# A change to a kernel

A Trainium2 kernel in raw Bass for eight cores. Each change is traced through the code before it is run; then its result is given, and at the end why.

## The inputs

From the reference program:

~~~python
kernel_name = 'mk_metaformer_d1_conv_nchw384_898b98'
~~~

The reference program's inputs, by name, type and shape, before any split over the cores:

~~~text
x: float32 [4, 384, 64, 64]
L0_conv_ln_w: float32 [96]
L0_conv_ln_b: float32 [96]
L0_conv_w_qkv: float32 [128, 96]
L0_conv_bn1_g: float32 [128]
L0_conv_bn1_b: float32 [128]
L0_conv_bn1_m: float32 [128]
L0_conv_bn1_v: float32 [128]
L0_conv_w_proj: float32 [384, 384]
L0_conv_bn2_g: float32 [384]
L0_conv_bn2_b: float32 [384]
L0_conv_bn2_m: float32 [384]
L0_conv_bn2_v: float32 [384]
L0_ffn_c_fc_1: float32 [1536, 32]
L0_ffn_c_fc_2: float32 [1, 12]
L0_ffn_c_proj_1: float32 [32, 1536]
L0_ffn_c_proj_2: float32 [12, 1]
~~~

## The kernel

This version passes the check below. Parts that the changes do not touch are left out, as marked.

~~~python
from contextlib import ExitStack
from itertools import chain
import numpy as np
import concourse.bass as bass
from concourse import mybir
F32, F16, BF16 = mybir.dt.float32, mybir.dt.float16, mybir.dt.bfloat16
ALU = mybir.AluOpType
ACT = mybir.ActivationFunctionType
AX = mybir.AxisListType
ds = bass.ds
B, C, H, W = 4, 384, 64, 64
N = H * W
CORES = 8
SHARES = CORES // B
OWN = N // SHARES
P = 128
PD, QK = 96, 16
QKV = 2 * QK + PD
KT = C // P
CH = 512
NCH = N // CH
NG = OWN // CH
TPC = CH // P
SKIP = C - PD
NT = N // P
DFF, DR, DB = 1536, 32, 12
JT = DFF // P
NSTK = 6 * QK
NROW = NSTK + 3
VP = 2 * PD + 2
VN = 2 * PD + 1
KPU = 2
NU = NT // KPU
UW = KPU * CH
RING = 4
LN_IN_EPS, LN_ATTN_EPS, LN_FFN_EPS, BN_EPS = 1e-6, 1e-5, 1e-5, 1e-5
F16_TOP = 2.0 ** 14
SKIP_SCALE = 2.0 ** 9
U_SCALE = 2.0 ** 9
W_TOP = 2.0 ** 12
TINY = 1e-30
SCALE = QK ** -0.5
EXP_SHIFT = 10 / SCALE
POOL_LOW = tuple(i for i in range(NU) if i not in (2, 7, 12))
DVE_HIGH = (2, 7)
DVE_LOW = tuple(i for i in range(NU) if i not in POOL_LOW)
ACT_HIGH = tuple(i for i in range(NU) if i not in DVE_HIGH)
NMX = TPC * NCH
LEAD = 3
SKIP_AT = (1, 3, 4, 7)
assert len(SKIP_AT) == NG
MAX_AT = [2, 0, 3, 3, 2, 2, 0, 3, 3, 3, 1, 0, 3, 3, 2, 2]
MAX_ROWS_AT = 11
FINISH_AT = (3, 5, 8, 13, 14)
LAST_FINISH_AT = (3, 5, 8, 10, 11)
assert len(FINISH_AT) == TPC + 1
MAX_EARLY = sum(MAX_AT[MAX_ROWS_AT:])
assert sum(MAX_AT) == NMX
N_QKV_LOADS, N_LOADS = 4, 14
TERMS = 3 * KT
PRODUCTS_AHEAD = (6, 6, 6, 0)
PRODUCTS_AT = [5] * 6 + [2] * 2 + [5, 5, 4, 3] + [2] * 6 + [3] * 6 + [3] * 3
assert sum(PRODUCTS_AHEAD) + sum(PRODUCTS_AT) == (NG - 1) * TPC * TERMS
DOWN_AFTER, Z_COPY_AFTER, Z_TURN_AFTER, LAST_TURN_AT = 6, 15, 19, (8, 10, 11)
EARLY_TURNS = {0: (0, 0, 5), 1: (0, 1, 4), 2: (0, 2, 5), 3: (1, 0, 4), 4: (1, 1, 5), 5: (1, 2, 4)}
EARLY_PRODUCTS, PRODUCTS_FROM = 6, 6
EARLY_OUT = (8, 9, 11, 12)
NORMALISE_AT, SPLIT_AT = 13, 15
WP_SCALED_AT, WP_HIGH_AT, WP_LOW_AT = (0, 4), (0, 8), (2, 13)
FC_HIGH_AT, FC_LOW_AT, FOLD_AT, SHIFT_AT = (1, 6), (2, 15), (3, 2), (3, 5)
MXC = NMX + 2
UP_BANKS = (0, 1, 2)
Z_BANK = 3
TILE_BANKS = (4, 5, 7)
TURN_BANK = 6
Z_AT = CH // 2
RESULTS_POOL = ((0, 1, 2, 3), (0, 1, 2, 3), (), (3,))
RESULTS_DVE = ((), (), (0, 1, 2, 3), (0, 1, 2))
LAST_STORES = (0, 3, 1, 2)
FIRST_MAX_BANKS = (4, 5, 6)
ROW_BANK, SET_UP_BANK = 3, 7
def first_max_bank(c, t):
    return FIRST_MAX_BANKS[(c * TPC + t) % len(FIRST_MAX_BANKS)]
def tile_bank(q, t):
    return TILE_BANKS[t % 2] if q == 0 else TILE_BANKS[((q - 1) * TPC + t) % len(TILE_BANKS)]
def u_bank(q):
    return Z_BANK if q == 0 else TURN_BANK
def max_tiles_at(i):
    first = sum(MAX_AT[MAX_ROWS_AT:i]) if i >= MAX_ROWS_AT else MAX_EARLY + sum(MAX_AT[:i])
    return range(first, first + MAX_AT[i])
def build(nc, A):
    ctx = ExitStack()
    with ctx:
        def sb(name, shape, dt=F32):
            return ctx.enter_context(nc.sbuf_tensor(name, shape, dt))
        def sem(name):
            return ctx.enter_context(nc.semaphore(name))
# ... lines 98 to 104 left out
        bias_qkv = sb("bias_qkv", [P, QKV])
# ... lines 106 to 120 left out
        ks = sb("ks", [P, N], BF16)
        qs = sb("qs", [P, OWN], BF16)
        vs = sb("vs", [P, NT, VP], F16)
        xm_hi = sb("xm_hi", [P, NG * TPC, C], F16)
        xm_lo = sb("xm_lo", [P, NG * TPC, C], F16)
        xtok = sb("xtok", [P, NCH, TPC, C])
        wide = sb("wide", [P, N])
# ... lines 128 to 133 left out
        p32 = pool32[:, 0:RING * UW].rearrange("p (r n) -> p r n", r=RING)
        p_hi = pool32[:, 4096:6144].bitcast(F16).rearrange("p (r n) -> p r n", r=RING)
        p_lo = pool32[:, 6144:8192].bitcast(F16).rearrange("p (r n) -> p r n", r=RING)
# ... lines 137 to 139 left out
        qkvf = sb("qkvf", [P, 2, TPC, QKV])
# ... lines 141 to 148 left out
        skip_s = sb("skip_s", [P, 2, TPC])
        skip_b = sb("skip_b", [P, 2, TPC])
        mxp = sb("mxp", [P, TPC, NCH])
        nm = sb("nm", [P, TPC])
        nmr = sb("nmr", [P, TPC])
        nms = sb("nms", [P, TPC, 3], BF16)
        acs = sb("acs", [P, TPC, VP])
        attn = sb("attn", [P, TPC, PD])
        rsum = sb("rsum", [P, TPC])
        cst = sb("cst", [P, 2, TPC, 6])
        cmv = sb("cmv", [P, 2, TPC, 2])
# ... lines 160 to 180 left out
        ps = ctx.enter_context(nc.psum_tensor("ps", [P, 8, 512], F32))
        def bank16(b, dt):
            return ps[:, b, :].bitcast(dt)
        w_loaded = sem("w_loaded")
        set_dve = sem("set_dve")
        set_pe = sem("set_pe")
        set_pool = sem("set_pool")
# ... lines 188 to 221 left out
        v_lo = sem("v_lo")
        st_ready = sem("st_ready")
        exp_done = sem("exp_done")
        high_act = sem("high_act")
        high_dve = sem("high_dve")
        low_dve = sem("low_dve")
        low_pool = sem("low_pool")
        pv_done = sem("pv_done")
        mx_ready = sem("mx_ready")
        mx_free = sem("mx_free")
        nm_step = sem("nm_step")
        acs_ready = sem("acs_ready")
        passed = sem("passed")
        post = sem("post")
        xt_ready = sem("xt_ready")
# ... lines 237 to 289 left out
        def _(pe):
            mm = pe.matmul
            def set_up_qkv():
                pe.wait_ge(w1_ready, 1)
                pe.transpose(ps[0:PD, SET_UP_BANK, 0:P], w1, ident[:, :])
                mm(ps[:, ROW_BANK, 0:P], ones[:, :], diag[:, :], start=True, stop=True).then_inc(set_pe, 1)
            def set_up_scales():
                pe.wait_ge(tau_ready, 1)
                for k in range(KT):
                    mm(ps[:, ROW_BANK, k * P:(k + 1) * P], ones[:, :], diag_bn[:, k, :], start=True, stop=True)
                mm(ps[0:PD, SET_UP_BANK, 0:1], ident[:, 2 * QK:], sc[:, 3:4], start=True, stop=True)
                pe.transpose(ps[0:4, SET_UP_BANK, 8:8 + P], tops[:, :], ident[:, :]).then_inc(set_pe, 1)
            def set_up_tops():
                pe.wait_ge(tops_ready, 1)
                mm(ps[:, SET_UP_BANK, 256:260], ones[0:4, :], diag_top, start=True, stop=True).then_inc(set_pe, 1)
# ... lines 305 to 325 left out
            def max_tile(gq, g, idx):
                t, c = divmod(idx, NCH)
                pe.wait_ge(mx_free, gq * MXC + idx + 1)
                mm(ps[:, 4 + idx % 2, :], qs[0:NSTK, ds(g * CH + t * P, P)], ks[0:NSTK, c * CH:(c + 1) * CH],
                   start=True, stop=True).then_inc(mx_ready, 1)
            def first_max_chunk(c):
                pe.wait_ge(stk_copied, c + 1)
                for t in range(TPC):
                    n = c * TPC + t
                    pe.wait_ge(mx_free, n + 3 - len(FIRST_MAX_BANKS))
                    mm(ps[:, first_max_bank(c, t), :], qs[0:NSTK, t * P:(t + 1) * P], ks[0:NSTK, ds(c * CH, CH)],
                       start=True, stop=True).then_inc(mx_ready, 1)
            def max_rows(gq):
                pe.wait_ge(mx_free, gq * MXC + NMX + 1)
                pe.wait_ge(nm_step, (gq + 1) * 6)
                for t in range(TPC):
                    last = pe.transpose(bank16(4, BF16)[0:3, t * P:(t + 1) * P], nms[:, t, :], ident_b[:, :])
                last.then_inc(mx_ready, 1)
            def scores(gq, g, i):
                n = gq * NU + i
                if i == 0:
                    pe.wait_ge(mx_free, (gq + 1) * MXC + 2)
                pe.wait_ge(exp_done, n + 1)
                for h in range(KPU):
                    kt = KPU * i + h
                    last = mm(ps[:, 2 * (i % 2) + h, :], ks[0:NROW, kt * P:(kt + 1) * P], qs[0:NROW, ds(g * CH, CH)],
                              start=True, stop=True)
                last.then_inc(st_ready, 1)
            def values(gq, i, between=None):
                if i in POOL_LOW:
                    pe.wait_ge(low_pool, (gq + 1) * len(POOL_LOW) + (POOL_LOW.index(i) + 1))
                else:
                    pe.wait_ge(low_dve, (gq + 1) * len(DVE_LOW) + (DVE_LOW.index(i) + 1))
                if i == 0 and gq >= 1:
                    pe.wait_ge(acs_ready, gq * 2)
                for h in range(KPU):
                    if h == 1 and between:
                        between()
                    kt = KPU * i + h
                    for t in range(TPC):
                        acc = ps[:, 6 + t // 2, (t % 2) * VP:(t % 2) * VP + VN]
                        at = h * CH + t * P
                        mm(acc, p_hi[:, i % RING, at:at + P], vs[:, kt, 0:VN],
                           start=(kt == 0 and t % 2 == 0), stop=False, skip_group_check=True)
                        last = mm(acc[:, 0:PD + 1], p_lo[:, i % RING, at:at + P], vs[:, kt, 0:PD + 1],
                                  start=False, stop=(kt == NT - 1), skip_group_check=True)
                last.then_inc(pv_done, 1)
            def group(gq, g, left):
                products = project(0)
                for i in range(NU):
                    tiles = list(max_tiles_at(i))
                    if left == 0 and i in EARLY_TURNS:
                        turn_input(*EARLY_TURNS[i])
                    def next_max():
                        if tiles and i < MAX_ROWS_AT and left >= 1:
                            max_tile(gq + 1, g + 1, tiles.pop(0))
                        if tiles and i > MAX_ROWS_AT and left >= 2:
                            max_tile(gq + 2, g + 2, tiles.pop(0))
                    next_max()
                    if i + LEAD < NU:
                        scores(gq, g, i + LEAD)
                    elif left >= 1:
                        scores(gq + 1, g + 1, i + LEAD - NU)
                    next_max()
                    if left == 0 and i == NU - 1:
                        pe.wait_ge(exp_done, NG * NU + 2)
                        for k in range(KT):
                            turn_input(2, k, UP_BANKS[k])
                    values(gq, i, next_max)
                    if left == 0 and i >= PRODUCTS_FROM:
                        for _ in range(EARLY_PRODUCTS):
                            next(products, None)
                    if i == MAX_ROWS_AT and left >= 1:
                        max_rows(gq + 1)
            def turn_input(q, k, bank):
                if k == 0:
                    pe.wait_ge(post, (q + 1) * 6)
                    pe.wait_ge(skip_lo, q + 1)
                if q <= 1 and q * KT + k >= 2:
                    pe.wait_ge(xt_copied, q * KT + k - 1)
                if q == NG - 1:
                    pe.wait_ge(acs_ready, NG * 2)
                    pe.wait_ge(xt_copied, q * KT + k)
                bk = bank16(bank, F16)
                for part, src in ((0, xm_hi), (1, xm_lo)):
                    for t in range(TPC):
                        last = pe.transpose(bk[:, part * CH + t * P:part * CH + (t + 1) * P],
                                            src[:, q * TPC + t, k * P:(k + 1) * P], ident_h[:, :])
                last.then_inc(xt_ready, 1)
            def project(q):
                terms = [(part, k, w) for k in range(KT) for part, w in ((0, wp_hi), (0, wp_lo), (1, wp_hi))]
                for t in range(TPC):
                    bk = ps[:, tile_bank(q, t), 0:C]
                    for n, (part, k, w) in enumerate(terms):
                        if n == 0:
                            pe.wait_ge(xt_copied, (q + 1) * KT)
                            if q == 0:
                                pe.wait_ge(wp_ready, 1)
                            if q == 0 and t < 2:
                                pe.wait_ge(xt_copied, 2 * KT)
                            elif q == 1 and t == 2:
                                pe.wait_ge(acs_ready, NG * 2)
                            elif q == 0 or q == 1 and t < 2:
                                pe.wait_ge(x1_ready, q * TPC + t - 1)
                            else:
                                pe.wait_ge(x1_ready, q * TPC + t + 1 - len(TILE_BANKS))
                        last = mm(bk, xc[q % 2][:, k, part, t * P:(t + 1) * P], w[:, k, :], start=(n == 0), stop=(n == TERMS - 1))
                        if n == TERMS - 1:
                            last.then_inc(y_ready, 1)
                        yield
# ... lines 436 to 468 left out
            def phase_c():
                products = chain(*(project(q) for q in range(1, NG)))
                for n in range(NG * JT + Z_TURN_AFTER - JT + 1):
                    q, j = divmod(n, JT)
                    if j == 0 and q < NG:
                        turn_u(q)
                        for _ in range(PRODUCTS_AHEAD[q]):
                            next(products)
                    if q < NG:
                        up(q, j)
                    if n in LAST_TURN_AT:
                        turn_input(NG - 1, LAST_TURN_AT.index(n), TURN_BANK)
                    if n < len(PRODUCTS_AT):
                        for _ in range(PRODUCTS_AT[n]):
                            next(products)
                    done, step = divmod(n - DOWN_AFTER, 4)
                    if step == 0 and 0 <= done < NG * JT // 4:
                        down(*divmod(done, JT // 4))
                    if n >= Z_TURN_AFTER and (n - Z_TURN_AFTER) % JT == 0:
                        turn_z((n - Z_TURN_AFTER) // JT)
# ... lines 489 to 513 left out
        def _(act):
# ... lines 515 to 575 left out
            def exponentials(gq, i):
                n = gq * NU + i
                scores = ps[:, 2 * (i % 2):2 * (i % 2) + 2, :]
                act.wait_ge(st_ready, n + 1)
                if i in ACT_HIGH:
                    act.wait_ge(pv_done, n + 1)
                    act.activation(p_hi[:, i % RING, :].rearrange("p (h n) -> p h n", h=KPU), scores, ACT.Exp,
                                   scale=SCALE).then_inc(high_act, 1)
                j = (i - RING) % NU
                if j in POOL_LOW:
                    act.wait_ge(low_pool, (gq + (1 if i >= RING else 0)) * len(POOL_LOW) + (POOL_LOW.index(j) + 1))
                else:
                    act.wait_ge(low_dve, (gq + (1 if i >= RING else 0)) * len(DVE_LOW) + (DVE_LOW.index(j) + 1))
                act.activation(p32[:, i % RING, :].rearrange("p (h n) -> p h n", h=KPU), scores, ACT.Exp,
                               scale=SCALE).then_inc(exp_done, 1)
            def group(g):
                for i in range(NU):
                    exponentials(g, i)
                    if (g, i) == WP_HIGH_AT:
                        act.wait_ge(wp_scaled, 1)
                        act.activation(wp_hi[:, :, :], wp_raw[:, :, :], ACT.Copy, scale=top[:, 5:6]).then_inc(wp_high, 1)
                    if (g, i) == FC_HIGH_AT:
                        act.activation(fc1[:, :], fc_raw[0:3 * DR, :], ACT.Copy, scale=top[0:3 * DR, 7:8]).then_inc(fc_high, 1)
            def gelu(q, j):
                n = q * JT + j
                act.wait_ge(h_ready, n + 1)
                if q >= 1 and j % 4 == 0:
                    act.wait_ge(down_done, (q - 1) * (JT // 4) + j // 4 + 1)
                act.activation(gel[:, j, :], ps[:, UP_BANKS[n % len(UP_BANKS)], :], ACT.Gelu, scale=gelu_scale[:, 0:1]).then_inc(g_ready, 1)
            def copy_z(q):
                act.wait_ge(down_done, (q + 1) * (JT // 4))
                if q >= 1:
                    act.wait_ge(zt_ready, q)
                act.activation(zs[:, :], ps[:, Z_BANK, :], ACT.Copy).then_inc(z_copied, 1)
            def copy_turned(q, k, bank):
                act.wait_ge(xt_ready, q * KT + k + 1)
                act.activation(xc[q % 2][:, k, :, :].rearrange("p a n -> p (a n)"), bank16(bank, F16),
                               ACT.Copy).then_inc(xt_copied, 1)
            def phase_c():
                for k in range(KT):
                    copy_turned(2, k, UP_BANKS[k])
                for n in range(NG * JT + Z_COPY_AFTER - JT + 1):
                    q, j = divmod(n, JT)
                    if q < NG:
                        gelu(q, j)
                    if n in LAST_TURN_AT:
                        copy_turned(NG - 1, LAST_TURN_AT.index(n), TURN_BANK)
                    if n >= Z_COPY_AFTER and (n - Z_COPY_AFTER) % JT == 0:
                        copy_z((n - Z_COPY_AFTER) // JT)
            def copy_row():
                act.wait_ge(set_pe, 2)
                act.activation(binv_row[:, :], ps[:, ROW_BANK, 0:C], ACT.Copy).then_inc(row_copied, 1)
# ... lines 628 to 647 left out
        def _(v):
# ... lines 649 to 652 left out
            def link(ins):
                steps[0] += 1
                ins.then_inc(set_dve, 1)
                v.wait_ge(set_dve, steps[0])
            def set_up_identities():
                link(v.tensor_copy(ident_h[:, :], ident[:, :]))
                link(v.tensor_copy(ident_b[:, :], ident[:, :]))
            link(v.memset(ones[:, :], 1.0))
            link(v.memset(expo[:, :], -0.5))
            link(v.memset(stk[:, :, :, NSTK:NROW], 1.0))
            link(v.memset(vs[:, :, PD:PD + 1], 1.0))
            def center_qkv():
                v.wait_ge(qkv_loaded, 16 * N_QKV_LOADS)
                link(v.tensor_scalar(bvar[:, 0:1], bn1[:, 3:4], BN_EPS, None, ALU.add))
                v.sem_inc(bn_var_ready, 1)
                v.tensor_tensor(w1, raw_qkv[:, :], ln[:, 0:PD], ALU.mult)
                link(v.tensor_tensor(junk, raw_qkv[:, :], ln[:, PD:], ALU.mult))
                v.tensor_reduce(sc[:, 1:2], w1, AX.X, ALU.add)
                link(v.tensor_reduce(sc[:, 0:1], junk, AX.X, ALU.add))
                v.tensor_scalar(sc[:, 1:2], sc[:, 1:2], 1.0 / PD, None, ALU.mult)
                link(v.tensor_tensor(sc[:, 0:1], sc[:, 0:1], bn1[:, 2:3], ALU.subtract))
                link(v.tensor_scalar(w1, w1, sc[:, 1:2], None, ALU.subtract))
                link(v.tensor_reduce(sc[:, 2:3], w1, AX.X, ALU.max, apply_absolute_value=True))
# ... lines 676 to 727 left out
            def late_set_up(at):
                if at == WP_SCALED_AT:
                    for k in range(KT):
                        last = v.scalar_tensor_tensor(wp_raw[:, k, :], wp_raw[:, k, :], col_scale[:, k:k + 1], binv_row[:, :],
                                                      ALU.mult, ALU.mult)
                    last.then_inc(wp_scaled, 1)
                if at == WP_LOW_AT:
                    v.wait_ge(wp_high, 1)
                    v.scalar_tensor_tensor(wp_lo[:, :, :], wp_raw[:, :, :], top[:, 5:6], wp_hi[:, :, :],
                                           ALU.mult, ALU.subtract).then_inc(wp_ready, 1)
                if at == FC_LOW_AT:
                    v.wait_ge(fc_high, 1)
                    v.scalar_tensor_tensor(fc1[DR:2 * DR, :], fc_raw[DR:2 * DR, :], top[DR:2 * DR, 7:8], fc1[DR:2 * DR, :],
                                           ALU.mult, ALU.subtract).then_inc(wp_ready, 1)
                if at == FOLD_AT:
                    link(v.tensor_reduce(sc[:, 7:8], fold[:, :], AX.X, ALU.max, apply_absolute_value=True))
                    link(v.tensor_scalar(sc[:, 8:9], sc[:, 7:8], TINY, 1.0 / U_SCALE, ALU.max, ALU.mult))
                    link(v.reciprocal(sc[:, 9:10], sc[:, 8:9]))
                    link(v.tensor_scalar(fold[:, :], fold[:, :], sc[:, 9:10], None, ALU.mult))
                    v.tensor_tensor(gelu_scale[:, :], top[:, 6:7], sc[:, 8:9], ALU.mult).then_inc(wp_ready, 1)
                if at == SHIFT_AT:
                    v.wait_ge(shift_step, 1)
                    v.wait_ge(skip_f, 1)
                    v.tensor_tensor(xtok[:, 0, :, :], xtok[:, 0, :, :],
                                    shift_row[:, :].unsqueeze(1).to_broadcast([P, TPC, C]), ALU.add).then_inc(residual_ready, 1)
# ... lines 753 to 769 left out
            def input_variance(j):
                v.wait_ge(a_stat, j * 2 + 2)
                if j >= 2:
                    v.wait_ge(a_rstd, j - 1)
                v.tensor_scalar(var[:, j % 2, 0, :], mv[:, j, :, 0, 1], LN_IN_EPS, None, ALU.add).then_inc(a_eps, 1)
            def attention_variance(j):
                v.wait_ge(a_eps, j + 1)
                v.scalar_tensor_tensor(var[:, j % 2, 1, :], var[:, j % 2, 0, :], LN_ATTN_EPS, mv[:, j, :, 1, 1],
                                       ALU.mult, ALU.add).then_inc(a_var, 1)
# ... lines 779 to 808 left out
            def max_tile(gq, idx):
                t, c = divmod(idx, NCH)
                v.wait_ge(mx_ready, gq * (NMX + 1) + idx + 1)
                v.tensor_reduce(mxp[:, t, c:c + 1], ps[:, 4 + idx % 2, :], AX.X, ALU.max).then_inc(mx_free, 1)
            def first_max(c, t):
                v.wait_ge(mx_ready, c * TPC + t + 1)
                v.tensor_reduce(mxp[:, t, c:c + 1], ps[:, first_max_bank(c, t), :], AX.X, ALU.max).then_inc(mx_free, 1)
            def max_parts(gq):
                v.wait_ge(mx_free, gq * MXC + NMX + 2)
                v.tensor_reduce(nmr[:, :], mxp[:, :, :], AX.X, ALU.max, negate=True).then_inc(nm_step, 1)
                v.wait_ge(nm_step, gq * 6 + 1)
                v.tensor_scalar(nm[:, :], nmr[:, :], EXP_SHIFT, None, ALU.add).then_inc(nm_step, 1)
                v.wait_ge(nm_step, gq * 6 + 2)
                v.tensor_copy(nms[:, :, 0], nm[:, :]).then_inc(nm_step, 1)
                v.wait_ge(nm_step, gq * 6 + 3)
                v.tensor_tensor(nmr[:, :], nm[:, :], nms[:, :, 0], ALU.subtract).then_inc(nm_step, 1)
                v.wait_ge(nm_step, gq * 6 + 4)
                v.tensor_copy(nms[:, :, 1], nmr[:, :]).then_inc(nm_step, 1)
                v.wait_ge(nm_step, gq * 6 + 5)
                v.tensor_tensor(nms[:, :, 2], nmr[:, :], nms[:, :, 1], ALU.subtract).then_inc(nm_step, 1)
            def max_rows(gq, g):
                v.wait_ge(mx_ready, (gq + 1) * (NMX + 1))
                v.tensor_copy(qs[NSTK:NROW, ds(g * CH, CH)], bank16(4, BF16)[0:3, 0:CH]).then_inc(mx_free, 2)
            def high_low(gq, i):
                n = gq * NU + i
                if i in DVE_HIGH:
                    v.wait_ge(exp_done, n + 3)
                    v.wait_ge(pv_done, n + 1)
                    v.tensor_copy(p_hi[:, i % RING, :], p32[:, i % RING, :]).then_inc(high_dve, 1)
                if i in DVE_LOW:
                    if i in DVE_HIGH:
                        v.wait_ge(high_dve, gq * len(DVE_HIGH) + (DVE_HIGH.index(i) + 1))
                    else:
                        v.wait_ge(high_act, gq * len(ACT_HIGH) + (ACT_HIGH.index(i) + 1))
                        v.wait_ge(exp_done, n + 3)
                    v.tensor_tensor(p_lo[:, i % RING, :], p32[:, i % RING, :], p_hi[:, i % RING, :],
                                    ALU.subtract).then_inc(low_dve, 1)
            def take_accumulators(gq):
                v.wait_ge(pv_done, (gq + 1) * NU + RING)
                for h in range(2):
                    v.tensor_copy(acs[:, 2 * h:2 * h + 2, 0:VN],
                                  ps[:, 6 + h, 0:2 * VP].rearrange("p (t n) -> p t n", t=2)[:, :, 0:VN]
                                  ).then_inc(acs_ready, 1)
            def finish_group(gq, g, step):
                at = ds(g * TPC, TPC)
                if step == 0:
                    v.wait_ge(acs_ready, (gq + 1) * 2)
                    v.reciprocal(rsum[:, :], acs[:, :, PD]).then_inc(post, 1)
                    v.tensor_tensor(attn[:, :, :], acs[:, :, 0:PD], acs[:, :, PD + 1:VN], ALU.add).then_inc(post, 1)
                if step == 1:
                    v.wait_ge(post, gq * 6 + 2)
                    v.tensor_tensor(attn[:, :, :], attn[:, :, :],
                                    rsum[:, :].unsqueeze(2).to_broadcast([P, TPC, PD]), ALU.mult).then_inc(post, 1)
                if step == 2:
                    v.wait_ge(post, gq * 6 + 3)
                    v.tensor_tensor(attn[:, :, :], attn[:, :, :],
                                    bias_qkv[:, 2 * QK:].unsqueeze(1).to_broadcast([P, TPC, PD]), ALU.add).then_inc(post, 1)
                if step == 3:
                    v.wait_ge(post, gq * 6 + 4)
                    v.tensor_scalar(xm_hi[:, at, 0:PD], attn[:, :, :], 0.0, None, ALU.max).then_inc(post, 1)
                if step == 4:
                    v.wait_ge(post, gq * 6 + 5)
                    v.scalar_tensor_tensor(xm_lo[:, at, 0:PD], attn[:, :, :], 0.0, xm_hi[:, at, 0:PD],
                                           ALU.max, ALU.subtract).then_inc(post, 1)
            def group(gq, g, first, left):
                for i in range(NU):
                    if i == 0 and not first:
                        take_accumulators(gq - 1)
                    for idx in max_tiles_at(i):
                        if i < MAX_ROWS_AT and left >= 1:
                            max_tile(gq + 1, idx)
                        if i > MAX_ROWS_AT and left >= 2:
                            max_tile(gq + 2, idx)
                    if i == MAX_ROWS_AT - 1 and left >= 1:
                        max_parts(gq + 1)
                    if i + 1 < NU:
                        high_low(gq, i + 1)
                    elif left >= 1:
                        high_low(gq + 1, 0)
                    if i == MAX_ROWS_AT and left >= 1:
                        max_rows(gq + 1, g + 1)
                    finish_at = FINISH_AT if left else LAST_FINISH_AT
                    if i in finish_at and not first:
                        finish_group(gq - 1, g - 1, finish_at.index(i))
                    late_set_up((g, i))
                    if left == 0 and i - 1 in EARLY_TURNS:
                        copy_turned(*EARLY_TURNS[i - 1])
                    if left == 0 and i in EARLY_OUT:
                        residual(0, EARLY_OUT.index(i))
                    if left == 0 and i == NORMALISE_AT:
                        normalise(0)
                    if left == 0 and i == SPLIT_AT:
                        split_u(0)
            def copy_turned(q, k, bank):
                v.wait_ge(xt_ready, q * KT + k + 1)
                v.tensor_copy(xc[q % 2][:, k, :, :].rearrange("p a n -> p (a n)"),
                              bank16(bank, F16)).then_inc(xt_copied, 1)
# ... lines 906 to 917 left out
            def tile_moments(q, t):
                v.wait_ge(c_stat, q * TPC + t + 1)
                v.sem_inc(passed, 1)
                v.bn_aggr(cmv[:, q % 2, t, :], cst[:, q % 2, t, :]).then_inc(c_moments, 1)
# ... lines 922 to 928 left out
            def normalise(q):
                tile_moments(q, TPC - 1)
                v.wait_ge(c_moments, (q + 1) * TPC)
                v.tensor_scalar(cvar[:, q % 2, :], cmv[:, q % 2, :, 1], LN_FFN_EPS, None, ALU.add).then_inc(c_var, 1)
                fold_tile(q, TPC - 1)
# ... lines 934 to 945 left out
            def copy_u(q):
                v.wait_ge(ut_ready, q + 1)
                v.tensor_copy(uc[:, q % 2, :], bank16(u_bank(q), F16)[0:3 * DR, 0:CH]).then_inc(ut_copied, 1)
            def copy_zt(q):
                v.wait_ge(zt_ready, q + 1)
                if q >= 2:
                    v.wait_ge(out_pool, sum(len(r) for r in RESULTS_POOL[:q - 1]))
                v.tensor_copy(ztok[:, q % 2, :, :].rearrange("p t a -> p (t a)"),
                              ps[:, TURN_BANK, Z_AT:Z_AT + TPC * DR]).then_inc(zt_copied, 1)
            def results(q):
# ... lines 956 to 961 left out
                for n in range(len(tiles) + 1):
# ... lines 963 to 967 left out
                    if 1 <= n:
                        t = tiles[n - 1]
                        v.wait_ge(spread_dve, before + n)
                        v.tensor_tensor(xtok[:, q, t, :], cent[:, t, :], xtok[:, q, t, :], ALU.add).then_inc(out_dve, 1)
            def phase_c():
                copy_u(0)
                take_accumulators(NG - 1)
                for step in range(TPC + 1):
                    finish_group(NG - 1, NG - 1, step)
                for q in range(1, NG):
                    for t in range(TPC):
                        residual(q, t)
                        if t == 0 and q >= 2:
                            copy_u(q - 1)
                    normalise(q)
                    if q >= 2:
                        copy_zt(q - 2)
                    split_u(q)
                copy_u(NG - 1)
                for q in range(NG - 2, NG):
                    copy_zt(q)
                    results(q)
            def phase_b():
                max_parts(0)
                max_rows(0, 0)
                for idx in range(MAX_EARLY):
                    max_tile(1, idx)
                high_low(0, 0)
                for g in range(NG):
                    group(g, g, g == 0, min(2, NG - 1 - g))
            center_qkv()
# ... lines 999 to 1036 left out
        def _(g):
            g.sem_inc(low_pool, len(POOL_LOW))
            def root(out, of, powers):
                return g.tensor_tensor(out, of, powers, ALU.pow)
            def rstd_a(j):
                g.wait_ge(a_var, j + 1)
                root(rstd[:, j, :, :].rearrange("p a t -> p (a t)"), var[:, j % 2, :, :].rearrange("p a t -> p (a t)"),
                     expo[:, :]).then_inc(a_rstd, 1)
            def split_qk(j):
# ... lines 1046 to 1050 left out
                g.wait_ge(qk_split, 3 * j + 2)
                g.tensor_tensor(parts[:, s, :, 2, :], rest[:, s, :, :], parts[:, s, :, 1, :], ALU.subtract).then_inc(qk_split, 1)
            def low_v(j):
                tiles = ds(j * TPC, TPC)
                g.wait_ge(v_hi, j + 1)
                g.tensor_tensor(vs[:, tiles, PD + 1:VN], qkvf[:, j % 2, :, 2 * QK:], vs[:, tiles, 0:PD],
                                ALU.subtract).then_inc(v_lo, 1)
            def low_skip(j):
                tiles = ds(j * TPC, TPC)
                g.wait_ge(skip_hi, j + 1)
                g.tensor_tensor(xm_lo[:, tiles, PD:C], skip[:, j % 2, :, :], xm_hi[:, tiles, PD:C],
                                ALU.subtract).then_inc(skip_lo, 1)
            def shift_residual(q):
                g.wait_ge(shift_step, 1)
                g.wait_ge(skip_f, q + 1)
                g.tensor_tensor(xtok[:, q, :, :], xtok[:, q, :, :],
                                shift_row[:, :].unsqueeze(1).to_broadcast([P, TPC, C]), ALU.add).then_inc(residual_ready, 1)
            def results(q):
# ... lines 1069 to 1075 left out
                for n, t in enumerate(RESULTS_POOL[q]):
                    g.wait_ge(spread_pool, before + n + 1)
                    g.tensor_tensor(xtok[:, q, t, :], spread[:, t, :], xtok[:, q, t, :], ALU.add).then_inc(out_pool, 1)
            def rstd_c(q, s):
                g.wait_ge(c_var, q + 1)
                g.tensor_tensor(crstd[:, s, :], cvar[:, s, :], expo[:, 0:TPC], ALU.pow).then_inc(c_rstd, 1)
            def low_parts(gq):
                for i in POOL_LOW:
                    if i in DVE_HIGH:
                        g.wait_ge(high_dve, gq * len(DVE_HIGH) + (DVE_HIGH.index(i) + 1))
                    else:
                        g.wait_ge(high_act, gq * len(ACT_HIGH) + (ACT_HIGH.index(i) + 1))
                    g.wait_ge(exp_done, gq * NU + i + 3)
                    g.tensor_tensor(p_lo[:, i % RING, :], p32[:, i % RING, :], p_hi[:, i % RING, :],
                                    ALU.subtract).then_inc(low_pool, 1)
            g.wait_ge(bn_var_ready, 1)
            root(binv[:, 0:1], bvar[:, 0:1], expo[:, 0:1]).then_inc(set_pool, 1)
# ... lines 1093 to 1129 left out
_WEIGHTS = {"L0_conv_ln_w": "ln_w", "L0_conv_ln_b": "ln_b", "L0_conv_w_qkv": "w_qkv",
# ... lines 1131 to 1134 left out
def shape_constants():
    return {"ident": np.eye(P, dtype=np.float32), "sum_parts": np.tile(np.eye(DR, dtype=np.float32), (P // DR, 1))}
def kernel(**inputs):
# ... lines 1138 to 1150 left out
    for core in range(CORES):
# ... lines 1152 to 1156 left out
    aps = {key[3:]: nc.dram_tensor(key, a.shape, mybir.dt.from_np(a.dtype), kind="ExternalInput").ap()
           for key, a in in_maps[0].items()}
    aps["out"] = nc.dram_tensor("out_0", (OWN, C), F32, kind="ExternalOutput").ap()
# ... lines 1160 to 1162 left out
    for core in range(CORES):
# ... lines 1164 to 1167 left out
~~~

## The check

Each version is built for the chip and then run in the instruction-level simulator with its race detector on. The run must end, and the outputs must be finite and agree with the reference within bounds. A version can fail by a data race, a semaphore race, a deadlock, NaN or inf, wrong values, a read of memory that it has not written, or a refusal by the build. The simulator fills memory that was never written with NaN and refuses most reads of bytes that still belong to an earlier tile.

## Change 1, to the kernel above

~~~diff
--- before.py
+++ after.py
@@ -41,19 +41,19 @@
 TINY = 1e-30
 SCALE = QK ** -0.5
 EXP_SHIFT = 10 / SCALE
-POOL_LOW = tuple(i for i in range(NU) if i not in (2, 7, 12))
-DVE_HIGH = (2, 7)
-DVE_LOW = tuple(i for i in range(NU) if i not in POOL_LOW)
-ACT_HIGH = tuple(i for i in range(NU) if i not in DVE_HIGH)
+FULL = (5, 13)
+DVE_LOW = (1, 9)
+POOL_LOW = tuple(i for i in range(NU) if i not in FULL + DVE_LOW)
+ACT_HIGH = tuple(i for i in range(NU) if i not in FULL)
+FULL_TILES = [KPU * i + h for i in FULL for h in range(KPU)]
 NMX = TPC * NCH
 LEAD = 3
 SKIP_AT = (1, 3, 4, 7)
 assert len(SKIP_AT) == NG
-MAX_AT = [2, 0, 3, 3, 2, 2, 0, 3, 3, 3, 1, 0, 3, 3, 2, 2]
+MAX_AT = [1, 2, 2, 2, 2, 2, 2, 2, 1, 3, 2, 0, 3, 3, 3, 2]
 MAX_ROWS_AT = 11
-FINISH_AT = (3, 5, 8, 13, 14)
-LAST_FINISH_AT = (3, 5, 8, 10, 11)
-assert len(FINISH_AT) == TPC + 1
+FINISH_AT = (3, 5, 6)
+FINISH_STEPS = 4
 MAX_EARLY = sum(MAX_AT[MAX_ROWS_AT:])
 assert sum(MAX_AT) == NMX
 N_QKV_LOADS, N_LOADS = 4, 14
@@ -85,6 +85,9 @@
     return TILE_BANKS[t % 2] if q == 0 else TILE_BANKS[((q - 1) * TPC + t) % len(TILE_BANKS)]
 def u_bank(q):
     return Z_BANK if q == 0 else TURN_BANK
+def acc_bank(g):
+    return 7 - g % 2
+SHIFT_BANK, SHIFT_COL = 7, 400
 def max_tiles_at(i):
     first = sum(MAX_AT[MAX_ROWS_AT:i]) if i >= MAX_ROWS_AT else MAX_EARLY + sum(MAX_AT[:i])
     return range(first, first + MAX_AT[i])
@@ -121,6 +124,7 @@
         ks = sb("ks", [P, N], BF16)
         qs = sb("qs", [P, OWN], BF16)
         vs = sb("vs", [P, NT, VP], F16)
+        vf = sb("vf", [P, len(FULL_TILES), PD + 1])
         xm_hi = sb("xm_hi", [P, NG * TPC, C], F16)
         xm_lo = sb("xm_lo", [P, NG * TPC, C], F16)
         xtok = sb("xtok", [P, NCH, TPC, C])
@@ -149,11 +153,7 @@
         skip_s = sb("skip_s", [P, 2, TPC])
         skip_b = sb("skip_b", [P, 2, TPC])
         mxp = sb("mxp", [P, TPC, NCH])
-        nm = sb("nm", [P, TPC])
-        nmr = sb("nmr", [P, TPC])
         nms = sb("nms", [P, TPC, 3], BF16)
-        acs = sb("acs", [P, TPC, VP])
-        attn = sb("attn", [P, TPC, PD])
         rsum = sb("rsum", [P, TPC])
         cst = sb("cst", [P, 2, TPC, 6])
         cmv = sb("cmv", [P, 2, TPC, 2])
@@ -181,6 +181,12 @@
         ps = ctx.enter_context(nc.psum_tensor("ps", [P, 8, 512], F32))
         def bank16(b, dt):
             return ps[:, b, :].bitcast(dt)
+        def acc_tile(g, t):
+            return ps[:, acc_bank(g), t * (PD + 1):(t + 1) * (PD + 1)]
+        def acc_values(g):
+            return ps[:, acc_bank(g), 0:TPC * (PD + 1)].rearrange("p (t n) -> p t n", t=TPC)
+        shift = ps[:, SHIFT_BANK, SHIFT_COL:SHIFT_COL + TPC]
+        shift_rest = ps[:, SHIFT_BANK, SHIFT_COL + TPC:SHIFT_COL + 2 * TPC]
         w_loaded = sem("w_loaded")
         set_dve = sem("set_dve")
         set_pe = sem("set_pe")
@@ -223,14 +229,12 @@
         st_ready = sem("st_ready")
         exp_done = sem("exp_done")
         high_act = sem("high_act")
-        high_dve = sem("high_dve")
         low_dve = sem("low_dve")
         low_pool = sem("low_pool")
         pv_done = sem("pv_done")
         mx_ready = sem("mx_ready")
         mx_free = sem("mx_free")
         nm_step = sem("nm_step")
-        acs_ready = sem("acs_ready")
         passed = sem("passed")
         post = sem("post")
         xt_ready = sem("xt_ready")
@@ -337,7 +341,7 @@
                        start=True, stop=True).then_inc(mx_ready, 1)
             def max_rows(gq):
                 pe.wait_ge(mx_free, gq * MXC + NMX + 1)
-                pe.wait_ge(nm_step, (gq + 1) * 6)
+                pe.wait_ge(nm_step, (gq + 1) * 5)
                 for t in range(TPC):
                     last = pe.transpose(bank16(4, BF16)[0:3, t * P:(t + 1) * P], nms[:, t, :], ident_b[:, :])
                 last.then_inc(mx_ready, 1)
@@ -346,6 +350,8 @@
                 if i == 0:
                     pe.wait_ge(mx_free, (gq + 1) * MXC + 2)
                 pe.wait_ge(exp_done, n + 1)
+                if (i - 2) % NU in DVE_LOW:
+                    pe.wait_ge(low_dve, (gq + (1 if i >= 2 else 0)) * len(DVE_LOW) + DVE_LOW.index((i - 2) % NU) + 1)
                 for h in range(KPU):
                     kt = KPU * i + h
                     last = mm(ps[:, 2 * (i % 2) + h, :], ks[0:NROW, kt * P:(kt + 1) * P], qs[0:NROW, ds(g * CH, CH)],
@@ -354,21 +360,30 @@
             def values(gq, i, between=None):
                 if i in POOL_LOW:
                     pe.wait_ge(low_pool, (gq + 1) * len(POOL_LOW) + (POOL_LOW.index(i) + 1))
+                elif i in DVE_LOW:
+                    pe.wait_ge(low_dve, (gq + 1) * len(DVE_LOW) + (DVE_LOW.index(i) + 1))
                 else:
-                    pe.wait_ge(low_dve, (gq + 1) * len(DVE_LOW) + (DVE_LOW.index(i) + 1))
-                if i == 0 and gq >= 1:
-                    pe.wait_ge(acs_ready, gq * 2)
+                    pe.wait_ge(exp_done, gq * NU + i + 3)
+                if i == 0 and gq >= 2:
+                    pe.wait_ge(post, (gq - 1) * FINISH_STEPS)
                 for h in range(KPU):
                     if h == 1 and between:
                         between()
                     kt = KPU * i + h
                     for t in range(TPC):
-                        acc = ps[:, 6 + t // 2, (t % 2) * VP:(t % 2) * VP + VN]
+                        acc = acc_tile(gq, t)
                         at = h * CH + t * P
-                        mm(acc, p_hi[:, i % RING, at:at + P], vs[:, kt, 0:VN],
-                           start=(kt == 0 and t % 2 == 0), stop=False, skip_group_check=True)
-                        last = mm(acc[:, 0:PD + 1], p_lo[:, i % RING, at:at + P], vs[:, kt, 0:PD + 1],
-                                  start=False, stop=(kt == NT - 1), skip_group_check=True)
+                        first, final = kt == 0 and t == 0, kt == NT - 1
+                        if i in FULL:
+                            last = mm(acc, p32[:, i % RING, at:at + P], vf[:, FULL_TILES.index(kt), :],
+                                      start=first, stop=final, skip_group_check=True)
+                        else:
+                            mm(acc, p_hi[:, i % RING, at:at + P], vs[:, kt, 0:PD + 1],
+                               start=first, stop=False, skip_group_check=True)
+                            mm(acc[:, 0:PD], p_hi[:, i % RING, at:at + P], vs[:, kt, PD + 1:VN],
+                               start=False, stop=False, skip_group_check=True)
+                            last = mm(acc, p_lo[:, i % RING, at:at + P], vs[:, kt, 0:PD + 1],
+                                      start=False, stop=final, skip_group_check=True)
                 last.then_inc(pv_done, 1)
             def group(gq, g, left):
                 products = project(0)
@@ -399,12 +414,11 @@
                         max_rows(gq + 1)
             def turn_input(q, k, bank):
                 if k == 0:
-                    pe.wait_ge(post, (q + 1) * 6)
+                    pe.wait_ge(post, (q + 1) * FINISH_STEPS)
                     pe.wait_ge(skip_lo, q + 1)
                 if q <= 1 and q * KT + k >= 2:
                     pe.wait_ge(xt_copied, q * KT + k - 1)
                 if q == NG - 1:
-                    pe.wait_ge(acs_ready, NG * 2)
                     pe.wait_ge(xt_copied, q * KT + k)
                 bk = bank16(bank, F16)
                 for part, src in ((0, xm_hi), (1, xm_lo)):
@@ -424,7 +438,7 @@
                             if q == 0 and t < 2:
                                 pe.wait_ge(xt_copied, 2 * KT)
                             elif q == 1 and t == 2:
-                                pe.wait_ge(acs_ready, NG * 2)
+                                pe.wait_ge(post, (NG - 1) * FINISH_STEPS)
                             elif q == 0 or q == 1 and t < 2:
                                 pe.wait_ge(x1_ready, q * TPC + t - 1)
                             else:
@@ -577,17 +591,20 @@
                 n = gq * NU + i
                 scores = ps[:, 2 * (i % 2):2 * (i % 2) + 2, :]
                 act.wait_ge(st_ready, n + 1)
+                if i in ACT_HIGH or (i - RING) % NU in FULL:
+                    act.wait_ge(pv_done, n + 1)
                 if i in ACT_HIGH:
-                    act.wait_ge(pv_done, n + 1)
                     act.activation(p_hi[:, i % RING, :].rearrange("p (h n) -> p h n", h=KPU), scores, ACT.Exp,
                                    scale=SCALE).then_inc(high_act, 1)
                 j = (i - RING) % NU
                 if j in POOL_LOW:
                     act.wait_ge(low_pool, (gq + (1 if i >= RING else 0)) * len(POOL_LOW) + (POOL_LOW.index(j) + 1))
+                if i in DVE_LOW:
+                    act.wait_ge(high_act, gq * len(ACT_HIGH) + ACT_HIGH.index(i) + 1)
+                    act.activation(scores, scores, ACT.Exp, scale=SCALE).then_inc(exp_done, 1)
                 else:
-                    act.wait_ge(low_dve, (gq + (1 if i >= RING else 0)) * len(DVE_LOW) + (DVE_LOW.index(j) + 1))
-                act.activation(p32[:, i % RING, :].rearrange("p (h n) -> p h n", h=KPU), scores, ACT.Exp,
-                               scale=SCALE).then_inc(exp_done, 1)
+                    act.activation(p32[:, i % RING, :].rearrange("p (h n) -> p h n", h=KPU), scores, ACT.Exp,
+                                   scale=SCALE).then_inc(exp_done, 1)
             def group(g):
                 for i in range(NU):
                     exponentials(g, i)
@@ -661,6 +678,7 @@
             link(v.memset(expo[:, :], -0.5))
             link(v.memset(stk[:, :, :, NSTK:NROW], 1.0))
             link(v.memset(vs[:, :, PD:PD + 1], 1.0))
+            link(v.memset(vf[:, :, PD:PD + 1], 1.0))
             def center_qkv():
                 v.wait_ge(qkv_loaded, 16 * N_QKV_LOADS)
                 link(v.tensor_scalar(bvar[:, 0:1], bn1[:, 3:4], BN_EPS, None, ALU.add))
@@ -815,65 +833,46 @@
                 v.tensor_reduce(mxp[:, t, c:c + 1], ps[:, first_max_bank(c, t), :], AX.X, ALU.max).then_inc(mx_free, 1)
             def max_parts(gq):
                 v.wait_ge(mx_free, gq * MXC + NMX + 2)
-                v.tensor_reduce(nmr[:, :], mxp[:, :, :], AX.X, ALU.max, negate=True).then_inc(nm_step, 1)
-                v.wait_ge(nm_step, gq * 6 + 1)
-                v.tensor_scalar(nm[:, :], nmr[:, :], EXP_SHIFT, None, ALU.add).then_inc(nm_step, 1)
-                v.wait_ge(nm_step, gq * 6 + 2)
-                v.tensor_copy(nms[:, :, 0], nm[:, :]).then_inc(nm_step, 1)
-                v.wait_ge(nm_step, gq * 6 + 3)
-                v.tensor_tensor(nmr[:, :], nm[:, :], nms[:, :, 0], ALU.subtract).then_inc(nm_step, 1)
-                v.wait_ge(nm_step, gq * 6 + 4)
-                v.tensor_copy(nms[:, :, 1], nmr[:, :]).then_inc(nm_step, 1)
-                v.wait_ge(nm_step, gq * 6 + 5)
-                v.tensor_tensor(nms[:, :, 2], nmr[:, :], nms[:, :, 1], ALU.subtract).then_inc(nm_step, 1)
+                v.tensor_reduce(shift, mxp[:, :, :], AX.X, ALU.max, negate=True).then_inc(nm_step, 1)
+                v.wait_ge(nm_step, gq * 5 + 1)
+                v.tensor_scalar(nms[:, :, 0], shift, EXP_SHIFT, None, ALU.add).then_inc(nm_step, 1)
+                v.wait_ge(nm_step, gq * 5 + 2)
+                v.scalar_tensor_tensor(shift_rest, shift, EXP_SHIFT, nms[:, :, 0], ALU.add, ALU.subtract).then_inc(nm_step, 1)
+                v.wait_ge(nm_step, gq * 5 + 3)
+                v.tensor_copy(nms[:, :, 1], shift_rest).then_inc(nm_step, 1)
+                v.wait_ge(nm_step, gq * 5 + 4)
+                v.tensor_tensor(nms[:, :, 2], shift_rest, nms[:, :, 1], ALU.subtract).then_inc(nm_step, 1)
             def max_rows(gq, g):
                 v.wait_ge(mx_ready, (gq + 1) * (NMX + 1))
                 v.tensor_copy(qs[NSTK:NROW, ds(g * CH, CH)], bank16(4, BF16)[0:3, 0:CH]).then_inc(mx_free, 2)
-            def high_low(gq, i):
+            def low_parts(gq, i):
                 n = gq * NU + i
-                if i in DVE_HIGH:
+                if i in DVE_LOW:
+                    v.wait_ge(high_act, gq * len(ACT_HIGH) + (ACT_HIGH.index(i) + 1))
                     v.wait_ge(exp_done, n + 3)
-                    v.wait_ge(pv_done, n + 1)
-                    v.tensor_copy(p_hi[:, i % RING, :], p32[:, i % RING, :]).then_inc(high_dve, 1)
-                if i in DVE_LOW:
-                    if i in DVE_HIGH:
-                        v.wait_ge(high_dve, gq * len(DVE_HIGH) + (DVE_HIGH.index(i) + 1))
-                    else:
-                        v.wait_ge(high_act, gq * len(ACT_HIGH) + (ACT_HIGH.index(i) + 1))
-                        v.wait_ge(exp_done, n + 3)
-                    v.tensor_tensor(p_lo[:, i % RING, :], p32[:, i % RING, :], p_hi[:, i % RING, :],
+                    v.tensor_tensor(p_lo[:, i % RING, :].rearrange("p (h n) -> p h n", h=KPU),
+                                    ps[:, 2 * (i % 2):2 * (i % 2) + 2, :],
+                                    p_hi[:, i % RING, :].rearrange("p (h n) -> p h n", h=KPU),
                                     ALU.subtract).then_inc(low_dve, 1)
-            def take_accumulators(gq):
-                v.wait_ge(pv_done, (gq + 1) * NU + RING)
-                for h in range(2):
-                    v.tensor_copy(acs[:, 2 * h:2 * h + 2, 0:VN],
-                                  ps[:, 6 + h, 0:2 * VP].rearrange("p (t n) -> p t n", t=2)[:, :, 0:VN]
-                                  ).then_inc(acs_ready, 1)
             def finish_group(gq, g, step):
                 at = ds(g * TPC, TPC)
                 if step == 0:
-                    v.wait_ge(acs_ready, (gq + 1) * 2)
-                    v.reciprocal(rsum[:, :], acs[:, :, PD]).then_inc(post, 1)
-                    v.tensor_tensor(attn[:, :, :], acs[:, :, 0:PD], acs[:, :, PD + 1:VN], ALU.add).then_inc(post, 1)
+                    v.wait_ge(pv_done, (gq + 1) * NU + RING)
+                    v.reciprocal(rsum[:, :], acc_values(gq)[:, :, PD]).then_inc(post, 1)
+                    v.wait_ge(post, gq * FINISH_STEPS + 1)
+                    for t in range(TPC):
+                        last = v.scalar_tensor_tensor(acc_tile(gq, t)[:, 0:PD], acc_tile(gq, t)[:, 0:PD], rsum[:, t:t + 1],
+                                                      bias_qkv[:, 2 * QK:], ALU.mult, ALU.add)
+                    last.then_inc(post, 1)
                 if step == 1:
-                    v.wait_ge(post, gq * 6 + 2)
-                    v.tensor_tensor(attn[:, :, :], attn[:, :, :],
-                                    rsum[:, :].unsqueeze(2).to_broadcast([P, TPC, PD]), ALU.mult).then_inc(post, 1)
+                    v.wait_ge(post, gq * FINISH_STEPS + 2)
+                    v.tensor_scalar(xm_hi[:, at, 0:PD], acc_values(gq)[:, :, 0:PD], 0.0, None, ALU.max).then_inc(post, 1)
                 if step == 2:
-                    v.wait_ge(post, gq * 6 + 3)
-                    v.tensor_tensor(attn[:, :, :], attn[:, :, :],
-                                    bias_qkv[:, 2 * QK:].unsqueeze(1).to_broadcast([P, TPC, PD]), ALU.add).then_inc(post, 1)
-                if step == 3:
-                    v.wait_ge(post, gq * 6 + 4)
-                    v.tensor_scalar(xm_hi[:, at, 0:PD], attn[:, :, :], 0.0, None, ALU.max).then_inc(post, 1)
-                if step == 4:
-                    v.wait_ge(post, gq * 6 + 5)
-                    v.scalar_tensor_tensor(xm_lo[:, at, 0:PD], attn[:, :, :], 0.0, xm_hi[:, at, 0:PD],
+                    v.wait_ge(post, gq * FINISH_STEPS + 3)
+                    v.scalar_tensor_tensor(xm_lo[:, at, 0:PD], acc_values(gq)[:, :, 0:PD], 0.0, xm_hi[:, at, 0:PD],
                                            ALU.max, ALU.subtract).then_inc(post, 1)
             def group(gq, g, first, left):
                 for i in range(NU):
-                    if i == 0 and not first:
-                        take_accumulators(gq - 1)
                     for idx in max_tiles_at(i):
                         if i < MAX_ROWS_AT and left >= 1:
                             max_tile(gq + 1, idx)
@@ -882,14 +881,13 @@
                     if i == MAX_ROWS_AT - 1 and left >= 1:
                         max_parts(gq + 1)
                     if i + 1 < NU:
-                        high_low(gq, i + 1)
+                        low_parts(gq, i + 1)
                     elif left >= 1:
-                        high_low(gq + 1, 0)
+                        low_parts(gq + 1, 0)
                     if i == MAX_ROWS_AT and left >= 1:
                         max_rows(gq + 1, g + 1)
-                    finish_at = FINISH_AT if left else LAST_FINISH_AT
-                    if i in finish_at and not first:
-                        finish_group(gq - 1, g - 1, finish_at.index(i))
+                    if i in FINISH_AT and not first:
+                        finish_group(gq - 1, g - 1, FINISH_AT.index(i))
                     late_set_up((g, i))
                     if left == 0 and i - 1 in EARLY_TURNS:
                         copy_turned(*EARLY_TURNS[i - 1])
@@ -971,8 +969,7 @@
                         v.tensor_tensor(xtok[:, q, t, :], cent[:, t, :], xtok[:, q, t, :], ALU.add).then_inc(out_dve, 1)
             def phase_c():
                 copy_u(0)
-                take_accumulators(NG - 1)
-                for step in range(TPC + 1):
+                for step in range(len(FINISH_AT)):
                     finish_group(NG - 1, NG - 1, step)
                 for q in range(1, NG):
                     for t in range(TPC):
@@ -992,7 +989,7 @@
                 max_rows(0, 0)
                 for idx in range(MAX_EARLY):
                     max_tile(1, idx)
-                high_low(0, 0)
+                low_parts(0, 0)
                 for g in range(NG):
                     group(g, g, g == 0, min(2, NG - 1 - g))
             center_qkv()
@@ -1053,8 +1050,13 @@
             def low_v(j):
                 tiles = ds(j * TPC, TPC)
                 g.wait_ge(v_hi, j + 1)
-                g.tensor_tensor(vs[:, tiles, PD + 1:VN], qkvf[:, j % 2, :, 2 * QK:], vs[:, tiles, 0:PD],
-                                ALU.subtract).then_inc(v_lo, 1)
+                last = g.tensor_tensor(vs[:, tiles, PD + 1:VN], qkvf[:, j % 2, :, 2 * QK:], vs[:, tiles, 0:PD], ALU.subtract)
+                full = [n for n, kt in enumerate(FULL_TILES) if kt // TPC == j]
+                if full:
+                    at = FULL_TILES[full[0]] % TPC
+                    last = g.tensor_copy(vf[:, full[0]:full[0] + len(full), 0:PD],
+                                         qkvf[:, j % 2, at:at + len(full), 2 * QK:])
+                last.then_inc(v_lo, 1)
             def low_skip(j):
                 tiles = ds(j * TPC, TPC)
                 g.wait_ge(skip_hi, j + 1)
@@ -1081,10 +1083,7 @@
                 g.tensor_tensor(crstd[:, s, :], cvar[:, s, :], expo[:, 0:TPC], ALU.pow).then_inc(c_rstd, 1)
             def low_parts(gq):
                 for i in POOL_LOW:
-                    if i in DVE_HIGH:
-                        g.wait_ge(high_dve, gq * len(DVE_HIGH) + (DVE_HIGH.index(i) + 1))
-                    else:
-                        g.wait_ge(high_act, gq * len(ACT_HIGH) + (ACT_HIGH.index(i) + 1))
+                    g.wait_ge(high_act, gq * len(ACT_HIGH) + (ACT_HIGH.index(i) + 1))
                     g.wait_ge(exp_done, gq * NU + i + 3)
                     g.tensor_tensor(p_lo[:, i % RING, :], p32[:, i % RING, :], p_hi[:, i % RING, :],
                                     ALU.subtract).then_inc(low_pool, 1)
~~~

### Trace

1. The hunks, in the diff's order.
   - Constants: `FULL = (5, 13)`, `DVE_LOW = (1, 9)`, `POOL_LOW` the other 12, `ACT_HIGH` 14 entries, `FULL_TILES` = [10, 11, 26, 27]; new `MAX_AT`, `FINISH_AT`, `FINISH_STEPS`.
   - `acc_bank(g) = 7 - g % 2`; `SHIFT_BANK, SHIFT_COL = 7, 400`.
   - SBUF: `vf` added; `nm`, `nmr`, `acs`, `attn` removed.
   - PSUM views `acc_tile`, `acc_values`, `shift`, `shift_rest`.
   - Semaphores `high_dve`, `acs_ready` removed; `nm_step` now counts 5 per group, `post` 4.
   - PE: `max_rows`, `scores` (extra `low_dve` wait), `values`, `turn_input`, `project`.
   - ACT: `exponentials` works in place in PSUM for units 1 and 9.
   - DVE: `vf` memset, `max_parts`, `low_parts`, `finish_group`, `group`, `phase_c`, `phase_b`.
   - Pool: `low_v` fills `vf`; `low_parts` loses its `high_dve` branch.

2. Space and counts. `vf` takes 4·97·4 = 1552 bytes per partition; the removed tensors took 16 + 16 + 3104 + 1536 = 4672, so SBUF use falls. `MAX_AT` sums to 15 + 1 + 3 + 2 + 0 + 11 = 32 = `NMX`. No entry exceeds 3, the number of `next_max` calls per unit. `MAX_EARLY` is 11, and printed PE and DVE code both derive it by name. Closed.

3. Is `vf` written before PE reads it? For j = 2, `full` = [0, 1] and `at` = 2, so tokens 2:4 go to tiles 0:2. For j = 6, tiles 26 and 27 go to entries 2:4. Columns 0:96 come from `qkvf[..., 2*QK:]`; column 96 comes from the linked memset. `v_lo` is raised by the later copy, so its old meaning holds: GPSIMD is FIFO on each core, and the copy's completion on all cores follows the subtract. The waiter on `v_lo` is left out.

4. Could ACT overwrite a `p32` slot that PE still reads in a FULL unit? The constants imply that `pv_done` carries an offset of `RING` = 4, so `pv_done >= n+1` means unit n−4 has finished.
   - Unit 13 reads slot 1. The next `p32` writer there is unit 5 of the next group, with no wait of its own because j = 1 is not FULL.
   - ACT's unit 1 in that group did run `act.wait_ge(pv_done, n + 1)`, which covers unit 13.
   - Unit 9's wait likewise covers unit 5 before unit 13 writes.
   - `p_hi` slot 1 at unit 1 is covered by the same wait.

5. Units 1 and 9 in place. ACT waits its own `high_act` before the second activation overwrites the scores, so the first read is complete. DVE reads after `exp_done >= n+3`, with one PSUM input and `p_hi` from SBUF; fp32 PSUM output is legal for ACT. Units 3 and 11 rewrite those banks, and `scores` waits `(gq+1)*2 + idx + 1` on `low_dve`. That matches a starting value of `len(DVE_LOW)`; the starting increment is left out.

6. Does that new wait deadlock? At PE i = 0, `scores(3)` needs DVE's `low_parts(1)`, which follows `MAX_AT[0]` = 1 max tile. PE's first `next_max` precedes `scores`, so the tile exists. At i = 8, `scores(11)` needs `low_parts(9)`, and `MAX_AT[8]` = 1 as well. ACT unit 1 needs values of the previous unit 13, already issued by PE. In the last group DVE's `copy_turned` at loops 1..6 follows turns issued at PE i = 0..5. No cycle appears.

7. Accumulators. Four tiles of 97 columns use 0:388 of one bank. `start` is set only for kt = 0, t = 0; it clears the bank's bits, so each other tile's first matmul overwrites and the rest add. Unit 0 is not FULL, and its first matmul covers all 97 columns. FULL matmuls have both operands fp32. Closed.

8. Reuse of accumulators. `finish_group` raises `post` 1 + 1 + 1 + 1 = 4 times. Group 2 reuses bank 7 after `post >= 4`, group 3 reuses bank 6 after `post >= 8`. `project(1)`, t = 2, lands in bank 7 and waits `post >= 12`, which covers group 2. `turn_input(3, ...)` waits `post >= 16` before bank 6. While group g−1 is finished, PE accumulates group g in the other bank. The in-place update has one PSUM tensor input, with `rsum` and the bias in SBUF.

9. `max_parts` operands. `shift` and `shift_rest` are fp32 at columns 400:404 and 404:408 of bank 7, past column 387. Each instruction takes one PSUM tensor and at most one SBUF tensor. The five steps are chained through `nm_step` at gq·5 + 1..4, and PE waits (gq+1)·5. Bytes and counts close.

10. Who else uses bank 7 while `max_parts` runs? DVE calls `max_parts(gq + 1)` in group gq at i = `MAX_ROWS_AT - 1` = 10.
    - gq = 1: PE accumulates in bank 6. Bank 7 holds group 0, finished by DVE at i = 6, and group 2's first values come later through the `qs` rows. Clean.
    - gq = 0: `acc_bank(0)` = 7. PE runs `values(0, i)` into bank 7 for i = 0..15, and DVE writes and reads bank 7 for `max_parts(1)` in the middle.
    - gq = 2: `acc_bank(2)` = 7 again, against `max_parts(3)`.

11. Is there an order for gq = 0? DVE's wait before the reduce is `mx_free >= 1*34 + 34`, meaning all 32 maxima of group 1 are read. The last of those tiles is issued in PE's i = 10: `MAX_AT[10]` = 2 puts one before `scores(13)` and one after it, both ahead of `values(0, 10)`. Once they are issued, PE is free to enter `values(0, 10)`, which waits only on `low_pool`. It waits on `nm_step` only in `max_rows(1)`, issued after `values(0, 11)`. So units 10 and 11 can stream into bank 7 while the five DVE instructions access columns 400:408 of it. No semaphore separates them in either direction.

12. Does the disjoint column range excuse this? The Trainium skill's PSUM page states that two engines on one bank and quadrant at the same time collide, whether they touch the same bytes or disjoint columns. Both engines cover all 128 partitions here, so every quadrant is shared. The old code kept these values in SBUF (`nm`, `nmr`), so the exposure is new. Whether the collision lands in a given cycle depends on timing, but the lack of order is certain.

13. Weighing. The waits in the rings, the FULL units, the finish and phase C all close in the printed lines. What remains is `shift` in bank 7 against PE's accumulation in bank 7, first met in group 0 near unit 10. The values would be right if no collision corrupted them, since the bytes are disjoint; a detector that looks only at bytes would let the version through. The forecast is a data race, as a PSUM bank conflict between DVE and PE.

Verdict before the run: it fails with a data race (chance of passing: 40 in 100).

### Result

The version failed with a data race.

~~~text
PsumBankConflict: PSUM bank conflict (core 0): DVE WRITE(ps) and the earlier PE WRITE(ps) both use PSUM bank 7, partitions 0-31, and nothing orders them: the earlier instruction is PE instruction #448 and engine DVE is only synchronized with PE instructions through #408.
Prior Instruction I-678 :  PE Matmult out=[dt.float32@ps_set+3584:[[4096, 128], [1, 96]]] in=[dt.float16@vs_set+4559:[[6208, 128], [1, 96]], dt.float16@pool32_set+11776:[[16384, 128], [1, 128]]] start_tensor_calc=False stop_tensor_calc=False tile_size=(128, 128) tile_position=(0, 0) 
Current Instruction I-3835 : DVE TensorReduce wait:S[mx_free]>=68 out=[dt.float32@ps_set+3984:[[4096, 128], [1, 4]]] in=[dt.float32@mxp_set:[[32, 128], [8, 4], [1, 8]]] op=AluOpType.max axis=AxisListType.X negate=True  update:S[nm_step]++1
~~~

## Trying a fix

Steps 10 to 12 found this. DVE waits for `mx_free` >= 68, the gq = 0 value of step 11, and writes `ps`+3984, column 400 of bank 7. PE's write at +3584, reading `vs`+4559, belongs to kt = 23, unit 11. `shift` and `shift_rest` can move to storage outside PE's accumulator banks.

~~~diff
--- before.py
+++ after.py
@@ -88,5 +88,4 @@
 def acc_bank(g):
     return 7 - g % 2
-SHIFT_BANK, SHIFT_COL = 7, 400
 def max_tiles_at(i):
     first = sum(MAX_AT[MAX_ROWS_AT:i]) if i >= MAX_ROWS_AT else MAX_EARLY + sum(MAX_AT[:i])
@@ -186,6 +185,6 @@
         def acc_values(g):
             return ps[:, acc_bank(g), 0:TPC * (PD + 1)].rearrange("p (t n) -> p t n", t=TPC)
-        shift = ps[:, SHIFT_BANK, SHIFT_COL:SHIFT_COL + TPC]
-        shift_rest = ps[:, SHIFT_BANK, SHIFT_COL + TPC:SHIFT_COL + 2 * TPC]
+        shift = sb("nm", [P, TPC])[:, :]
+        shift_rest = sb("nmr", [P, TPC])[:, :]
         w_loaded = sem("w_loaded")
         set_dve = sem("set_dve")
~~~

With both temporaries in SBUF, `max_parts` touches no PSUM bank, and its five `nm_step` links still order every read after its write. The two tensors add 32 bytes per partition, far less than the change freed. The accumulators, the FULL units and the in-place units stay as changed. The risk is a fault that the first stop hid, such as in group 1's finish of bank 7 or the left-out starting count of `low_dve`; the printed waits for these close. Chance of passing: 87 in 100.

The patched version passed the check.

The passing run confirms the cause and the values; the patched version was not run on a chip. The patch cures the fault without adding a wait and gives up only the scratch in PSUM. Bank 5, idle once the maxima are read, is another place by the printed waits, untested. The forecast's "group 1's finish of bank 7" is wrong: during group 1, DVE finishes group 0's bank 7; group 1's own bank is 6.

## Why change 1 failed

The deciding rule, from the detector's message and the Trainium skill's PSUM page, is bank × quadrant, disjoint columns included. Before the change `nm` and `nmr` kept these values in SBUF, so `max_parts` touched no accumulator bank and needed no order against PE's accumulation. A chip would be harmed when the accesses overlap: status 1004 and damaged data (not run).

The trace in hindsight. The forecast was right, and by the right cause. Steps 10 and 11 decided it, and step 12 supplied the rule for disjoint columns.

One sentence of step 9 is inexact, without effect on the verdict: the opening `tensor_reduce` takes no PSUM input, only `mxp` from SBUF, while the other four instructions take one each, so the limit of one PSUM input is kept.

Steps 3, 4 and 5 rested partly on left-out lines: the waiter on `v_lo`, the offset of `pv_done` and the starting count of `low_dve`. The patched version keeps all three as they were and passed, which settles them for the checker. Step 10's last case, group 2 against `max_parts(3)`, is gone from the patched version too, where `max_parts` works in SBUF for every group.

To carry over. When values move from SBUF into PSUM, even into spare columns, find every other engine that may use the same bank and quadrant at that time, group by group where the banks alternate. Semaphores must order those accesses, directly or through other engines, even where the columns are disjoint.
